# A change to a kernel

A Trainium2 kernel in raw Bass. Each change is traced through the code before it is run; then its result is given, and at the end why.

## The inputs

From the reference program:

~~~python
kernel_name = 'mk_prb_d1_jaxref_r4_01b6f6'
~~~

The reference program's inputs, by name, type and shape:

~~~text
L0_attn_X: float32 [8, 1024, 256]
L0_attn_W_Q: float32 [8, 256, 32]
L0_attn_W_K: float32 [8, 256, 32]
L0_attn_W_V: float32 [8, 256, 32]
L0_attn_W_G: float32 [256, 256]
L0_attn_W_O: float32 [256, 256]
L0_attn_gn_weight: float32 [256]
L0_attn_gn_bias: float32 [256]
L0_ffn_w_gate: float32 [704, 256]
L0_ffn_w_up: float32 [704, 256]
L0_ffn_w_down: float32 [256, 704]
~~~

## The kernel

This version passes the check below. Parts that the changes do not touch are left out, as marked.

~~~python
import math
from contextlib import ExitStack
import numpy as np
import concourse.bass as bass
from concourse import mybir
F32 = mybir.dt.float32
F16 = mybir.dt.float16
BF16 = mybir.dt.bfloat16
F32R = mybir.dt.float32r
ALU = mybir.AluOpType
ACT = mybir.ActivationFunctionType
AX_X = mybir.AxisListType.X
P = 128
B, S, D = 8, 1024, 256
H, HD = 8, 32
G = 2
HG = H // G
F = 704
FH = F // 2
CHUNKS = S // P
TILES = B * CHUNKS
KD = D // P
KF = -(-F // P)
FL = F - (KF - 1) * P
NW = 2 * F // P
BLOCK = 16
UNROLL = 4
EPS = 1e-5
SCALE_BASE = 128
GROW = 2.0**22 * 16 / 15
LEAST = 2.0**22 * (1 + 2.0**-7)
DOWN = 1 - 2.0**-23
def tables():
# ... lines 34 to 55 left out
    causal = np.tile((np.arange(P)[None, :] >= np.arange(P)[:, None])[:, None, :], (1, HG, 1))
    keep = np.tile(np.arange(TILES + 1)[None, :] % CHUNKS != 0, (P, 1))
    return dict(
        cos=cos, sin=sin, move=move.reshape(P, G * P), causal=causal.reshape(P, HG * P), keep=keep,
        ident=np.eye(P),
    )
def block_kernel(nc, x, w_q, w_k, w_v, w_g, w_o, gn_w, gn_b, w_gate, w_up, w_down, cos_d, sin_d,
# ... lines 63 to 65 left out
    with ExitStack() as ctx:
        def sb(name, shape, dt=F32):
            return ctx.enter_context(nc.sbuf_tensor(name, shape, dt))
        def sem(name):
            return ctx.enter_context(nc.semaphore(name))
        per_tile = {}
        def stage(name, ops=1):
            made = sem(name)
            per_tile[name] = ops
            return made
        def upto(name, n, ops=None):
            return n * per_tile[name] + (per_tile[name] if ops is None else ops)
        w_qkvg = sb("w_qkvg", [P, KD, 4 * D])
        w_out = sb("w_out", [P, KD, D])
        w_qkvg_hi = sb("w_qkvg_hi", [P, KD, 4 * D], F32R)
        w_qkvg_lo = sb("w_qkvg_lo", [P, KD, 4 * D], F32R)
        w_gu_hi = sb("w_gu_hi", [P, KD, 2 * F], F32R)
        w_gu_lo = sb("w_gu_lo", [P, KD, 2 * F], F32R)
        w_dn_hi = sb("w_dn_hi", [P, KF, D], F32R)
        w_dn_lo = sb("w_dn_lo", [P, KF, D], F32R)
        gnw = sb("gnw", [P, D])
        gnb = sb("gnb", [P, D])
# ... lines 88 to 92 left out
        ident = sb("ident", [P, P])
# ... lines 94 to 98 left out
        NBW = (NW * D + KD * F) // BLOCK
# ... lines 100 to 106 left out
        xn = sb("xn", [P, 2, D])
# ... lines 108 to 113 left out
        xq = sb("xq", [P, 2, D])
        xT = sb("xT", [P, 2 * KD, P])
        xT_hi = sb("xT_hi", [P, 2 * KD, P], F32R)
        xT_lo = sb("xT_lo", [P, 2 * KD, P], F32R)
# ... lines 118 to 120 left out
        val = sb("val", [P, 2, D])
        gate = sb("gate", [P, D])
        gate_w = sb("gate_w", [P, 2, D])
        gate_b = sb("gate_b", [P, 2, D])
        kT = sb("kT", [P, G, P])
        qT = sb("qT", [P, G, P])
        q_diag = sb("q_diag", [P, G, HG, P])
# ... lines 128 to 136 left out
        zT = sb("zT", [P, KD, P])
# ... lines 138 to 147 left out
        hT_hi = sb("hT_hi", [P, KF, P], F32R)
        hT_lo = sb("hT_lo", [P, KF, P], F32R)
        y_out = sb("y_out", [P, 2, D])
        bank = [ctx.enter_context(nc.psum_tensor(f"bank{i}", [P, 512], F32)) for i in range(8)]
        b_xT = b_zT = bank[0]
        b_qkT = b_kv = b_move = bank[1]
        b_qk = bank[2]
        b_s = [bank[2], bank[6]]
        b_vg = b_y = bank[3]
# ... lines 157 to 159 left out
        b_out = bank[7]
        w_landed = sem("w_landed")
        c_landed = sem("c_landed")
# ... lines 163 to 171 left out
        x_quant = stage("x_quant", 8)
# ... lines 173 to 176 left out
        centred = stage("centred", 3)
        normed = stage("normed", 5)
# ... lines 179 to 183 left out
        gates = stage("gates", 2)
        gn_rstd = stage("gn_rstd")
        h_divided = stage("h_divided")
        xT_low = stage("xT_low")
        hT_low = stage("hT_low", 2)
        v_copy = stage("v_copy")
        gate_silu = stage("gate_silu")
        silus = stage("silus", 2)
        qk_copy = stage("qk_copy", 2 + HG)
        z_copy = stage("z_copy")
        hT_copy = stage("hT_copy", 4)
        state_copy = stage("state_copy", HG)
        xT_copy = stage("xT_copy", 2)
# ... lines 197 to 199 left out
        x_turned = stage("x_turned")
        qk_ready = stage("qk_ready")
        vg_ready = stage("vg_ready")
        gu_ready = stage("gu_ready", 2)
# ... lines 204 to 206 left out
        s_ready = stage("s_ready", 2)
        kv_ready = stage("kv_ready")
        y_ready = stage("y_ready")
        moved = stage("moved")
        out_ready = stage("out_ready")
        def steps(eng, step):
            for i in range(-2, FIRST):
                step(i, i % UNROLL)
            steady = (TILES - 3 - FIRST) // UNROLL * UNROLL
            with eng.Fori(0, steady // UNROLL) as turn:
                for k in range(FIRST, FIRST + UNROLL):
                    step(turn * UNROLL + k, k % UNROLL, inside=True)
            for i in range(steady + FIRST, TILES + 1):
                step(i, i % UNROLL)
        def exists(n, inside):
            return inside or 0 <= n < TILES
        def blocks(ap):
            return ap.rearrange("p (b k) -> p b k", k=BLOCK)
        def heads(ap):
            return ap.rearrange("p (h d) -> p h d", d=HD)
        def pairs(ap):
            return ap.rearrange("p (n t) -> p n t", t=2)
        def spread(ap, k=BLOCK):
            return ap.unsqueeze(2).broadcast_to([P, ap.shape[1], k])
# ... lines 231 to 245 left out
        def _(sp):
            gate_tiles, rest = divmod(F, P)
            raw_gu = raw[:, 0:NW * D].rearrange("p (j d) -> p j d", d=D)
            sp.dma_start(raw_gu[:, 0:gate_tiles, :],
                         w_gate[0:gate_tiles * P, :].rearrange("(j p) d -> p j d", p=P)).then_inc(w_landed, 16)
            sp.dma_start(raw_gu[0:rest, gate_tiles, :], w_gate[gate_tiles * P:F, :]).then_inc(w_landed, 16)
            sp.dma_start(raw_gu[rest:P, gate_tiles, :], w_up[0:P - rest, :]).then_inc(w_landed, 16)
            sp.dma_start(raw_gu[:, gate_tiles + 1:NW, :],
                         w_up[P - rest:F, :].rearrange("(j p) d -> p j d", p=P)).then_inc(w_landed, 16)
            sp.dma_start(raw[:, NW * D:].rearrange("p (j f) -> p j f", f=F),
                         w_down.rearrange("(j p) f -> p j f", p=P)).then_inc(w_landed, 16)
            def load(n, slot, inside):
                if inside or n >= UNROLL:
                    sp.wait_ge(summed, upto("summed", n - UNROLL))
                if inside or n >= 1:
                    sp.wait_ge(loaded, upto("loaded", n - 1))
                sp.dma_start(x_in[:, slot, :], x_t[bass.ds(n * P, P), :]).then_inc(loaded, 16)
            def step(i, u, inside=False):
                if not inside and i == -2:
                    for n in range(3):
                        load(n, n, False)
                if exists(i - 1, inside):
                    sp.wait_ge(summed, upto("summed", i - 1))
                    if inside or i - 1 >= 1:
                        sp.wait_ge(stored, upto("stored", i - 2))
                    sp.dma_start(out_t[bass.ds((i - 1) * P, P), :], y_out[:, (u - 1) % 2, :]).then_inc(stored, 16)
                if inside or 0 <= i < TILES - 3:
                    load(i + 3, (u + 3) % UNROLL, inside)
            steps(sp, step)
            sp.wait_ge(stored, upto("stored", TILES - 1))
        @block.gpsimd
        def _(pool):
            pool.memset(q_diag[:], 0.0).then_inc(cleared, 1)
            pool.memset(state[:], 0.0).then_inc(cleared, 1)
            pool.memset(power[:], -0.5).then_inc(cleared, 1)
            pool.wait_ge(cleared, 3)
            def step(i, u, inside=False):
                if exists(i - 1, inside):
                    pool.wait_ge(h_quant, upto("h_quant", i - 1, 4))
                    pool.tensor_tensor(blocks(h_quot[:]), blocks(h[:, (u - 1) % 2, :]), spread(h_inv[:]),
                                       ALU.mult).then_inc(h_divided, 1)
                if exists(i, inside):
                    pool.wait_ge(rope, upto("rope", i))
                    if inside or i >= 2:
                        pool.wait_ge(kv_ready, upto("kv_ready", i - 2))
                    pool.tensor_tensor(qk[:, u % 2, :], qk_cos[:], qk_sin[:], ALU.add).then_inc(rope_add, 1)
                if exists(i - 1, inside):
                    pool.wait_ge(normed, upto("normed", i - 1, 2))
                    pool.tensor_tensor(y_rstd[:], y_var[:], power[:], ALU.pow).then_inc(gn_rstd, 1)
                if exists(i + 2, inside):
                    pool.wait_ge(norm, upto("norm", i + 2, 3))
                    pool.tensor_tensor(rstd[:], var_eps[:], power[:, 0:1], ALU.pow).then_inc(x_rstd, 1)
                if exists(i, inside):
                    pool.wait_ge(gate_silu, upto("gate_silu", i))
                    if not inside and i == 0:
                        pool.wait_ge(c_landed, 16 * CONSTS)
                    if inside or i >= 2:
                        pool.wait_ge(normed, upto("normed", i - 2))
                    pool.tensor_tensor(gate_w[:, u % 2, :], gate[:], gnw[:], ALU.mult).then_inc(gates, 1)
                    pool.tensor_tensor(gate_b[:, u % 2, :], gate[:], gnb[:], ALU.mult).then_inc(gates, 1)
                if exists(i + 2, inside):
                    pool.wait_ge(x_quant, upto("x_quant", i + 2, 4))
                    pool.tensor_tensor(blocks(x_quot[:]), blocks(xn[:, u % 2, :]), spread(x_inv[:]),
                                       ALU.mult).then_inc(x_divided, 1)
                if exists(i - 1, inside):
                    half = KF // 2
                    if inside or i >= 2:
                        pool.wait_ge(out_ready, upto("out_ready", i - 2))
                    for part in range(2):
                        ks = slice(part * half, (part + 1) * half)
                        pool.wait_ge(hT_copy, upto("hT_copy", i - 1, 2 * part + 2))
                        pool.tensor_tensor(hT_lo[:, ks, :], hT[:, ks, :], hT_hi[:, ks, :].bitcast(F32),
                                           ALU.subtract).then_inc(hT_low, 1)
                if exists(i + 1, inside):
                    pool.wait_ge(xT_copy, upto("xT_copy", i + 1))
                    if inside or i >= 0:
                        pool.wait_ge(gu_ready, upto("gu_ready", i))
                    pool.tensor_tensor(xT_lo[:], xT[:], xT_hi[:].bitcast(F32), ALU.subtract).then_inc(xT_low, 1)
            steps(pool, step)
        @block.vector
        def _(dve):
            dve.wait_ge(w_landed, 16 * 5)
            dve.tensor_reduce(w_inv[:], blocks(raw[:]), AX_X, ALU.max, apply_absolute_value=True).then_inc(w_ops, 1)
            dve.wait_ge(w_ops, 1)
            dve.tensor_scalar(w_scale[:], w_inv[:], 1.0 / 6.0, 1e-12, ALU.mult, ALU.max).then_inc(w_ops, 1)
            dve.wait_ge(w_ops, 2)
            dve.reciprocal(w_inv[:], w_scale[:]).then_inc(w_ops, 1)
            dve.wait_ge(w_ops, 3)
            dve.tensor_scalar(w_inv[:], w_inv[:], DOWN, None, ALU.mult).then_inc(w_ops, 1)
            dve.wait_ge(w_ops, 4)
            dve.tensor_tensor(blocks(w_quot[:]), blocks(raw[:]), spread(w_inv[:]), ALU.mult).then_inc(w_ops, 1)
            dve.wait_ge(w_abs, 1)
            dve.tensor_scalar(w_magic[:], w_magic[:], LEAST, None, ALU.max).then_inc(w_ops, 1)
            dve.wait_ge(w_ops, 6)
            dve.tensor_tensor(w_quot[:], w_quot[:], w_magic[:], ALU.add).then_inc(w_ops, 1)
            dve.wait_ge(w_ops, 7)
            dve.tensor_tensor(w_grid[:], w_quot[:], w_magic[:], ALU.subtract).then_inc(w_ops, 1)
            dve.wait_ge(w_ops, 8)
            dve.tensor_tensor(blocks(raw[:]), blocks(w_grid[:]), spread(w_scale[:]), ALU.mult).then_inc(w_ops, 1)
            dve.wait_ge(c_landed, 16 * CONSTS)
            dve.wait_ge(w_high, 1)
            dve.tensor_tensor(w_qkvg_lo[:], w_qkvg[:], w_qkvg_hi[:].bitcast(F32), ALU.subtract).then_inc(w_low, 1)
            for m, (hi, lo, src) in enumerate(weight_groups()):
                dve.wait_ge(w_high, m + 2)
                dve.tensor_tensor(lo, src, hi.bitcast(F32), ALU.subtract).then_inc(w_low, 1)
            def step(i, u, inside=False):
                here, last, ahead = exists(i, inside), exists(i - 1, inside), exists(i + 2, inside)
                v, w = (u - 1) % 2, (u + 2) % UNROLL
                hl = h[:, v, :]
                if last:
                    dve.wait_ge(y_ready, upto("y_ready", i - 1))
                    dve.tensor_reduce(y_mean[:], heads(b_y[:, 0:D]), AX_X, ALU.add).then_inc(centred, 1)
                    dve.wait_ge(h_mul, upto("h_mul", i - 1))
                    dve.tensor_reduce(h_max[:], blocks(hl), AX_X, ALU.max,
                                      apply_absolute_value=True).then_inc(h_quant, 1)
                    dve.wait_ge(centred, upto("centred", i - 1, 1))
                    dve.tensor_scalar(y_mean[:], y_mean[:], 1.0 / HD, None, ALU.mult).then_inc(centred, 1)
                    dve.wait_ge(h_quant, upto("h_quant", i - 1, 1))
                    dve.tensor_scalar(h_scale[:], h_max[:], 1.0 / 6.0, 1e-12, ALU.mult, ALU.max).then_inc(h_quant, 1)
                    dve.wait_ge(centred, upto("centred", i - 1, 2))
                    dve.tensor_tensor(heads(y_cent[:]), heads(b_y[:, 0:D]), spread(y_mean[:], HD),
                                      ALU.subtract).then_inc(centred, 1)
                    dve.wait_ge(h_quant, upto("h_quant", i - 1, 2))
                    dve.reciprocal(h_max[:], h_scale[:]).then_inc(h_quant, 1)
                if here:
                    dve.wait_ge(qk_ready, upto("qk_ready", i))
                    if not inside and i == 0:
                        dve.wait_ge(c_landed, 16 * CONSTS)
                    if inside or i >= 1:
                        dve.wait_ge(rope_add, upto("rope_add", i - 1))
                    dve.tensor_tensor(qk_cos[:], b_qk[:, :], cos[:], ALU.mult).then_inc(rope, 1)
                if last:
                    dve.wait_ge(h_quant, upto("h_quant", i - 1, 3))
                    if inside or i >= 2:
                        dve.wait_ge(h_divided, upto("h_divided", i - 2))
                    dve.tensor_scalar(h_inv[:], h_max[:], DOWN, None, ALU.mult).then_inc(h_quant, 1)
                if here:
                    dve.tensor_tensor(pairs(qk_sin[:]), pairs(b_qk[:, :])[:, :, ::-1], pairs(sin[:]),
                                      ALU.mult).then_inc(rope, 1)
                if ahead:
                    dve.wait_ge(loaded, upto("loaded", i + 2))
                    dve.bn_stats(stats[:], x_in[:, w, :]).then_inc(norm, 1)
                if last:
                    dve.wait_ge(squared, upto("squared", i - 1))
                    dve.tensor_reduce(y_var[:], heads(y_sq[:]), AX_X, ALU.add).then_inc(normed, 1)
                if ahead and last:
                    dve.wait_ge(norm, upto("norm", i + 2, 1))
                if last:
                    dve.wait_ge(normed, upto("normed", i - 1, 1))
                    dve.tensor_scalar(y_var[:], y_var[:], 1.0 / HD, EPS, ALU.mult, ALU.add).then_inc(normed, 1)
                if ahead:
                    if not last:
# ... lines 398 to 405 left out
                if here:
                    dve.wait_ge(silus, upto("silus", i, 1))
                    dve.tensor_tensor(h[:, u % 2, 0:FH], silu[:, 0, :], b_up[0][:, 0:FH], ALU.mult).then_inc(h_mul, 1)
                if last:
                    dve.wait_ge(h_quant, upto("h_quant", i - 1, 5))
                    dve.tensor_tensor(h_quot[:], h_quot[:], h_magic[:], ALU.add).then_inc(h_quant, 1)
                    dve.wait_ge(gn_rstd, upto("gn_rstd", i - 1))
                    dve.tensor_tensor(heads(y_cent[:]), heads(y_cent[:]), spread(y_rstd[:], HD),
                                      ALU.mult).then_inc(normed, 1)
                    dve.wait_ge(h_quant, upto("h_quant", i - 1, 6))
                    dve.tensor_tensor(h_grid[:], h_quot[:], h_magic[:], ALU.subtract).then_inc(h_quant, 1)
                    dve.wait_ge(normed, upto("normed", i - 1, 3))
                    dve.wait_ge(gates, upto("gates", i - 1))
                    dve.tensor_tensor(y_cent[:], y_cent[:], gate_w[:, v, :], ALU.mult).then_inc(normed, 1)
                    dve.wait_ge(h_quant, upto("h_quant", i - 1, 7))
                    if inside or i >= 2:
                        dve.wait_ge(h_turned, upto("h_turned", i - 2))
                    dve.tensor_tensor(blocks(hq[:]), blocks(h_grid[:]), spread(h_scale[:]),
                                      ALU.mult).then_inc(h_quant, 1)
                    dve.wait_ge(normed, upto("normed", i - 1, 4))
                    if inside or i >= 2:
                        dve.wait_ge(z_turned, upto("z_turned", i - 2))
                    dve.tensor_tensor(z[:], y_cent[:], gate_b[:, v, :], ALU.add).then_inc(normed, 1)
                if ahead:
                    dve.wait_ge(x_rstd, upto("x_rstd", i + 2))
                    if inside or i >= 0:
                        dve.wait_ge(x_turned, upto("x_turned", i))
                    dve.tensor_scalar(xn[:, w % 2, :], x_in[:, w, :], mean_var[:, 0:1], rstd[:],
                                      ALU.subtract, ALU.mult).then_inc(norm, 1)
                if here:
                    dve.wait_ge(silus, upto("silus", i, 2))
                    dve.tensor_tensor(h[:, u % 2, FH:F], silu[:, 1, :], b_up[1][:, 0:FH], ALU.mult).then_inc(h_mul, 1)
                if ahead:
                    dve.wait_ge(norm, upto("norm", i + 2))
                    dve.tensor_reduce(x_max[:], blocks(xn[:, w % 2, :]), AX_X, ALU.max,
                                      apply_absolute_value=True).then_inc(x_quant, 1)
                    dve.wait_ge(x_quant, upto("x_quant", i + 2, 1))
                    dve.tensor_scalar(x_scale[:], x_max[:], 1.0 / 6.0, 1e-12, ALU.mult, ALU.max).then_inc(x_quant, 1)
                    dve.wait_ge(x_quant, upto("x_quant", i + 2, 2))
                    dve.reciprocal(x_max[:], x_scale[:]).then_inc(x_quant, 1)
                    dve.wait_ge(x_quant, upto("x_quant", i + 2, 3))
                    dve.tensor_scalar(x_inv[:], x_max[:], DOWN, None, ALU.mult).then_inc(x_quant, 1)
                if here:
                    for g in range(G):
                        dve.wait_ge(s_ready, upto("s_ready", i, g + 1))
                        if g == 0 and (inside or i >= 1):
                            dve.wait_ge(y_ready, upto("y_ready", i - 1))
                        dve.tensor_tensor(probs[:, g, :], b_s[g][:, :], causal[:], ALU.mult).then_inc(masked, 1)
                if ahead:
                    dve.wait_ge(x_abs, upto("x_abs", i + 2))
                    dve.tensor_scalar(x_magic[:], x_magic[:], LEAST, None, ALU.max).then_inc(x_quant, 1)
                if here:
                    dve.wait_ge(kv_ready, upto("kv_ready", i))
                    if inside or i >= 1:
                        dve.wait_ge(state_copy, upto("state_copy", i - 1))
                        dve.wait_ge(moved, upto("moved", i - 1))
                    else:
                        dve.wait_ge(cleared, 3)
                    dve.tensor_tensor(state_kv[:], state[:], b_kv[:, 0:D], ALU.add).then_inc(kv_add, 1)
                if ahead:
                    dve.wait_ge(x_quant, upto("x_quant", i + 2, 5))
                    dve.tensor_tensor(x_quot[:], x_quot[:], x_magic[:], ALU.add).then_inc(x_quant, 1)
                if last:
                    dve.wait_ge(out_ready, upto("out_ready", i - 1))
                    if inside or i - 1 >= 2:
                        dve.wait_ge(stored, upto("stored", i - 3))
                    dve.tensor_tensor(y_out[:, v, :], b_out[:, 0:D], x_in[:, (u - 1) % UNROLL, :],
                                      ALU.add).then_inc(summed, 1)
                if ahead:
                    dve.wait_ge(x_quant, upto("x_quant", i + 2, 6))
                    dve.tensor_tensor(x_grid[:], x_quot[:], x_magic[:], ALU.subtract).then_inc(x_quant, 1)
                    dve.wait_ge(x_quant, upto("x_quant", i + 2, 7))
                    dve.tensor_tensor(blocks(xq[:, w % 2, :]), blocks(x_grid[:]), spread(x_scale[:]),
                                      ALU.mult).then_inc(x_quant, 1)
            steps(dve, step)
        @block.scalar
        def _(act):
            n = 0
            for c, src in enumerate((w_q, w_k, w_v)):
                for k in range(KD):
                    act.dma_start(
                        w_qkvg[:, k, c * D:(c + 1) * D].rearrange("p (h d) -> p h d", d=HD),
                        src[:, k * P:(k + 1) * P, :].rearrange("h p d -> p h d")).then_inc(c_landed, 16)
                    n += 1
            for dst, src in (
                (w_qkvg[:, :, 3 * D:4 * D], w_g.rearrange("(k p) d -> p k d", p=P)),
                (w_out[:], w_o.rearrange("(k p) d -> p k d", p=P)),
                (gnw[:], gn_w.rearrange("(a d) -> a d", a=1).broadcast_to([P, D])),
                (gnb[:], gn_b.rearrange("(a d) -> a d", a=1).broadcast_to([P, D])),
                (cos[:], cos_d), (sin[:], sin_d), (move[:], move_d.rearrange("p (g c) -> p g c", g=G)),
                (causal[:], causal_d), (keep[:], keep_d), (ident[:], ident_d),
            ):
                act.dma_start(dst, src).then_inc(c_landed, 16)
                n += 1
            assert n == CONSTS
            act.wait_ge(w_ops, 5)
            act.activation(w_magic[:], w_quot[:], ACT.Abs, scale=GROW).then_inc(w_abs, 1)
            act.wait_ge(c_landed, 16 * CONSTS)
            act.activation(w_qkvg_hi[:], w_qkvg[:], ACT.Copy).then_inc(w_high, 1)
            for m, (hi, lo, src) in enumerate(weight_groups()):
                act.wait_ge(w_turned, m + 1)
                act.activation(hi, src, ACT.Copy).then_inc(w_high, 1)
            def step(i, u, inside=False):
                here, last, ahead = exists(i, inside), exists(i - 1, inside), exists(i + 2, inside)
                if last:
                    act.wait_ge(centred, upto("centred", i - 1))
                    act.activation(y_sq[:], y_cent[:], ACT.Square).then_inc(squared, 1)
                if here:
                    act.wait_ge(vg_ready, upto("vg_ready", i))
                    if inside or i >= 2:
                        act.wait_ge(y_ready, upto("y_ready", i - 2))
                    act.activation(val[:, u % 2, :], b_vg[:, 0:D], ACT.Copy).then_inc(v_copy, 1)
                    if inside or i >= 1:
                        act.wait_ge(gates, upto("gates", i - 1))
                    act.activation(gate[:], b_vg[:, D:2 * D], ACT.Silu).then_inc(gate_silu, 1)
                if last:
                    act.wait_ge(h_divided, upto("h_divided", i - 1))
                    if inside or i >= 2:
                        act.wait_ge(h_quant, upto("h_quant", i - 2, 7))
                    act.activation(h_magic[:], h_quot[:], ACT.Abs, scale=GROW).then_inc(h_abs, 1)
                if here:
                    for k in range(2):
                        act.wait_ge(gu_ready, upto("gu_ready", i, k + 1))
                        if inside or i >= 1:
                            act.wait_ge(h_mul, upto("h_mul", i - 1, k + 1))
                        act.activation(silu[:, k, :], b_gate[k][:, 0:FH], ACT.Silu).then_inc(silus, 1)
                    act.wait_ge(qk_turned, upto("qk_turned", i))
                    if inside or i >= 1:
                        act.wait_ge(y_ready, upto("y_ready", i - 1))
                    else:
                        act.wait_ge(cleared, 3)
                    turned = b_qkT[:, :].rearrange("p (w g c) -> p w g c", w=2, g=G)
                    act.activation(kT[:], turned[:, 1], ACT.Copy).then_inc(qk_copy, 1)
                    for r in range(HG):
                        rows = slice(r * HD, (r + 1) * HD)
                        act.activation(q_diag[rows, :, r, :], turned[rows, 0], ACT.Copy).then_inc(qk_copy, 1)
                    act.activation(qT[:], turned[:, 0], ACT.Copy).then_inc(qk_copy, 1)
                if last:
                    half = KF // 2
                    if inside or i >= 2:
                        act.wait_ge(out_ready, upto("out_ready", i - 2))
                        act.wait_ge(hT_low, upto("hT_low", i - 2))
                    for part in range(2):
                        ks = slice(part * half, (part + 1) * half)
                        src = b_hT[part][:, 0:half * P].rearrange("p (k c) -> p k c", k=half)
                        act.wait_ge(h_turned, upto("h_turned", i - 1, part + 1))
                        act.activation(hT_hi[:, ks, :], src, ACT.Copy).then_inc(hT_copy, 1)
                        act.activation(hT[:, ks, :], src, ACT.Copy).then_inc(hT_copy, 1)
                    act.wait_ge(z_turned, upto("z_turned", i - 1))
                    act.activation(zT[:], b_zT[:, 0:D].rearrange("p (k c) -> p k c", k=KD), ACT.Copy).then_inc(z_copy, 1)
                if ahead:
                    act.wait_ge(x_divided, upto("x_divided", i + 2))
                    act.activation(x_magic[:], x_quot[:], ACT.Abs, scale=GROW).then_inc(x_abs, 1)
                if exists(i + 1, inside):
                    act.wait_ge(x_turned, upto("x_turned", i + 1))
                    if inside or i >= 0:
                        act.wait_ge(gu_ready, upto("gu_ready", i))
                        act.wait_ge(xT_low, upto("xT_low", i))
                    src = b_xT[:, :].rearrange("p (k c) -> p k c", k=2 * KD)
                    act.activation(xT_hi[:], src, ACT.Copy).then_inc(xT_copy, 1)
                    act.activation(xT[:], src, ACT.Copy).then_inc(xT_copy, 1)
                if here:
                    act.wait_ge(moved, upto("moved", i))
                    for r in range(HG):
                        rows = slice(r * HD, (r + 1) * HD)
                        at = lambda t: t[:, 0:D].rearrange("p (g c) -> p g c", g=G)[rows, :, rows]
                        act.activation(at(state), at(b_move), ACT.Copy,
                                       scale=keep[rows, bass.ds(i + 1, 1)]).then_inc(state_copy, 1)
            steps(act, step)
        @block.tensor
        def _(pe):
            pe.wait_ge(c_landed, 16 * CONSTS)
            pe.wait_ge(w_ops, W_STEPS)
            m = 0
            def group(sources):
                nonlocal m
                if m >= 8:
                    pe.wait_ge(w_low, m - 6)
                for j, src in enumerate(sources):
                    ins = pe.transpose(bank[m % 8][0:src.shape[1], j * P:(j + 1) * P], src, ident[:])
                ins.then_inc(w_turned, 1)
                m += 1
            for k in range(KD):
# ... lines 589 to 594 left out
            pe.wait_ge(w_low, 1 + W_GROUPS)
            def product(out, hi, lo, w_hi, w_lo, k, start=False, stop=False):
                pe.matmul(out, hi[:, k], w_hi[:, k], start=start, stop=False)
                pe.matmul(out, hi[:, k], w_lo[:, k], start=False, stop=False)
                return pe.matmul(out, lo[:, k], w_hi[:, k], start=False, stop=stop)
            def step(i, u, inside=False):
                here, last = exists(i, inside), exists(i - 1, inside)
                if here:
                    pe.wait_ge(xT_copy, upto("xT_copy", i))
                    if inside or i >= 1:
                        pe.wait_ge(masked, upto("masked", i - 1, 1))
                    pe.wait_ge(xT_low, upto("xT_low", i))
                    for k in range(KD):
                        ins = product(b_qk[:, :], xT_hi, xT_lo, w_qkvg_hi[:, :, 0:2 * D], w_qkvg_lo[:, :, 0:2 * D],
                                      k, start=k == 0, stop=k == KD - 1)
                    ins.then_inc(qk_ready, 1)
                    if last:
                        pe.wait_ge(centred, upto("centred", i - 1))
                    for k in range(KD):
                        ins = product(b_vg[:, :], xT_hi, xT_lo, w_qkvg_hi[:, :, 2 * D:], w_qkvg_lo[:, :, 2 * D:],
                                      k, start=k == 0, stop=k == KD - 1)
                    ins.then_inc(vg_ready, 1)
                    for half in range(2):
                        if half == 0 and (inside or i >= 2):
                            pe.wait_ge(hT_copy, upto("hT_copy", i - 2))
                        if half == 1 and last:
                            pe.wait_ge(masked, upto("masked", i - 1, 2))
                        if half == 1 and (inside or i >= 2):
                            pe.wait_ge(summed, upto("summed", i - 2))
                        for dst, c in ((b_gate[half], half * FH), (b_up[half], F + half * FH)):
                            for k in range(KD):
                                ins = product(dst[:, 0:FH], xT_hi[:, KD:], xT_lo[:, KD:], w_gu_hi[:, :, c:c + FH],
                                              w_gu_lo[:, :, c:c + FH], k, start=k == 0, stop=k == KD - 1)
                        ins.then_inc(gu_ready, 1)
                    pe.wait_ge(rope_add, upto("rope_add", i))
                    if inside or i >= 1:
                        pe.wait_ge(state_copy, upto("state_copy", i - 1))
                    for k in range(2 * G):
                        ins = pe.transpose(b_qkT[:, k * P:(k + 1) * P], qk[:, u % 2, k * P:(k + 1) * P], ident[:])
                    ins.then_inc(qk_turned, 1)
                if last:
                    pe.wait_ge(h_quant, upto("h_quant", i - 1))
                    for part in range(2):
                        if here and part == 0:
                            pe.wait_ge(silus, upto("silus", i, 1))
                        if here and part == 1:
                            pe.wait_ge(h_mul, upto("h_mul", i, 1))
                        for j in range(KF // 2):
                            at = min((part * (KF // 2) + j) * P, F - P)
                            ins = pe.transpose(b_hT[part][:, j * P:(j + 1) * P], hq[:, at:at + P], ident[:])
                        ins.then_inc(h_turned, 1)
                if here:
                    pe.wait_ge(qk_copy, upto("qk_copy", i))
                    for g in range(G):
                        if g == 1:
                            pe.wait_ge(silus, upto("silus", i, 2))
                        pe.matmul(b_s[g][:, :], kT[:, g, :], q_diag[:, g].rearrange("p h c -> p (h c)"),
                                  start=True, stop=True).then_inc(s_ready, 1)
                if last:
                    pe.wait_ge(normed, upto("normed", i - 1))
                    if here:
                        pe.wait_ge(xT_copy, upto("xT_copy", i))
                    for k in range(KD):
                        ins = pe.transpose(b_zT[:, k * P:(k + 1) * P], z[:, k * P:(k + 1) * P], ident[:])
                    ins.then_inc(z_turned, 1)
                if here:
                    pe.wait_ge(v_copy, upto("v_copy", i))
                    for g in range(G):
                        cols = slice(g * P, (g + 1) * P)
                        ins = pe.matmul(b_kv[:, cols], qk[:, u % 2, D + g * P:D + (g + 1) * P],
                                        val[:, u % 2, cols], start=True, stop=True)
                    ins.then_inc(kv_ready, 1)
                if exists(i + 1, inside):
                    pe.wait_ge(x_quant, upto("x_quant", i + 1))
                    if last:
                        pe.wait_ge(z_copy, upto("z_copy", i - 1))
                    for j in range(2 * KD):
                        src = (xn if j < KD else xq)[:, (u + 1) % 2, (j % KD) * P:(j % KD + 1) * P]
                        ins = pe.transpose(b_xT[:, j * P:(j + 1) * P], src, ident[:])
                    ins.then_inc(x_turned, 1)
                if last:
                    pe.wait_ge(z_copy, upto("z_copy", i - 1))
                    if here:
                        pe.wait_ge(h_mul, upto("h_mul", i))
                    for k in range(KD):
                        pe.matmul(b_out[:, 0:D], zT[:, k, :], w_out[:, k, :], start=k == 0, stop=False)
                    pe.wait_ge(hT_copy, upto("hT_copy", i - 1))
                    pe.wait_ge(hT_low, upto("hT_low", i - 1))
                    for k in range(KF):
                        lo = P - FL if k == KF - 1 else 0
                        ins = product(b_out[:, 0:D], hT_hi[lo:P], hT_lo[lo:P], w_dn_hi[lo:P], w_dn_lo[lo:P],
                                      k, stop=k == KF - 1)
                    ins.then_inc(out_ready, 1)
                if here:
                    pe.wait_ge(masked, upto("masked", i))
                    pe.wait_ge(gate_silu, upto("gate_silu", i))
                    if inside or i >= 1:
                        pe.wait_ge(state_copy, upto("state_copy", i - 1))
                    for g in range(G):
                        cols = slice(g * P, (g + 1) * P)
                        pe.matmul(b_y[:, cols], qT[:, g, :], state[:, cols], start=True, stop=False)
                        for r in range(HG):
                            cols = slice((g * HG + r) * HD, (g * HG + r + 1) * HD)
                            ins = pe.matmul(b_y[:, cols], probs[:, g, r * P:(r + 1) * P], val[:, u % 2, cols],
                                            start=False, stop=r == HG - 1)
                    ins.then_inc(y_ready, 1)
                    pe.wait_ge(kv_add, upto("kv_add", i))
                    for g in range(G):
                        cols = slice(g * P, (g + 1) * P)
                        ins = pe.matmul(b_move[:, cols], move[:, g, :], state_kv[:, cols], start=True, stop=True)
                    ins.then_inc(moved, 1)
            steps(pe, step)
FIRST = 3
CONSTS = 3 * KD + 10
W_STEPS = 9
W_GROUPS = KD * (-(-2 * F // 512)) + 2 * KD
_INS = ["L0_attn_X", "L0_attn_W_Q", "L0_attn_W_K", "L0_attn_W_V", "L0_attn_W_G", "L0_attn_W_O",
        "L0_attn_gn_weight", "L0_attn_gn_bias", "L0_ffn_w_gate", "L0_ffn_w_up", "L0_ffn_w_down"]
def kernel(**inputs):
# ... lines 714 to 716 left out
    from concourse.bass_utils import run_bass_kernel_spmd as _run
    nc = _bacc.Bacc("TRN2", target_bir_lowering=False, num_devices=1)
    arrays, args = {}, []
    for name in _INS:
# ... lines 721 to 723 left out
    for name, a in arrays.items():
        args.append(nc.dram_tensor(name, a.shape, _mybir.dt.from_np(a.dtype), kind="ExternalInput").ap())
    args.append(nc.dram_tensor("out_0_dram", (B, S, D), _mybir.dt.float32, kind="ExternalOutput").ap())
# ... lines 727 to 730 left out
~~~

## The check

Each version is built for the chip and then run in the instruction-level simulator with its race detector on. The run must end, and the outputs must be finite and agree with the reference within bounds. A version can fail by a data race, a semaphore race, a deadlock, NaN or inf, wrong values, a read of memory that it has not written, or a refusal by the build. The simulator fills memory that was never written with NaN and refuses most reads of bytes that still belong to an earlier tile.

## Change 1, to the kernel above

~~~diff
--- before.py
+++ after.py
@@ -295,18 +295,15 @@
                 if exists(i + 2, inside):
                     pool.wait_ge(norm, upto("norm", i + 2, 3))
                     pool.tensor_tensor(rstd[:], var_eps[:], power[:, 0:1], ALU.pow).then_inc(x_rstd, 1)
-                if exists(i, inside):
-                    pool.wait_ge(gate_silu, upto("gate_silu", i))
-                    if not inside and i == 0:
-                        pool.wait_ge(c_landed, 16 * CONSTS)
-                    if inside or i >= 2:
-                        pool.wait_ge(normed, upto("normed", i - 2))
-                    pool.tensor_tensor(gate_w[:, u % 2, :], gate[:], gnw[:], ALU.mult).then_inc(gates, 1)
-                    pool.tensor_tensor(gate_b[:, u % 2, :], gate[:], gnb[:], ALU.mult).then_inc(gates, 1)
                 if exists(i + 2, inside):
                     pool.wait_ge(x_quant, upto("x_quant", i + 2, 4))
                     pool.tensor_tensor(blocks(x_quot[:]), blocks(xn[:, u % 2, :]), spread(x_inv[:]),
                                        ALU.mult).then_inc(x_divided, 1)
+                if exists(i + 1, inside):
+                    pool.wait_ge(xT_copy, upto("xT_copy", i + 1))
+                    if inside or i >= 0:
+                        pool.wait_ge(vg_ready, upto("vg_ready", i))
+                    pool.tensor_tensor(xT_lo[:], xT[:], xT_hi[:].bitcast(F32), ALU.subtract).then_inc(xT_low, 1)
                 if exists(i - 1, inside):
                     half = KF // 2
                     if inside or i >= 2:
@@ -316,11 +313,14 @@
                         pool.wait_ge(hT_copy, upto("hT_copy", i - 1, 2 * part + 2))
                         pool.tensor_tensor(hT_lo[:, ks, :], hT[:, ks, :], hT_hi[:, ks, :].bitcast(F32),
                                            ALU.subtract).then_inc(hT_low, 1)
-                if exists(i + 1, inside):
-                    pool.wait_ge(xT_copy, upto("xT_copy", i + 1))
-                    if inside or i >= 0:
-                        pool.wait_ge(gu_ready, upto("gu_ready", i))
-                    pool.tensor_tensor(xT_lo[:], xT[:], xT_hi[:].bitcast(F32), ALU.subtract).then_inc(xT_low, 1)
+                if exists(i, inside):
+                    pool.wait_ge(gate_silu, upto("gate_silu", i))
+                    if not inside and i == 0:
+                        pool.wait_ge(c_landed, 16 * CONSTS)
+                    if inside or i >= 2:
+                        pool.wait_ge(normed, upto("normed", i - 2))
+                    pool.tensor_tensor(gate_w[:, u % 2, :], gate[:], gnw[:], ALU.mult).then_inc(gates, 1)
+                    pool.tensor_tensor(gate_b[:, u % 2, :], gate[:], gnb[:], ALU.mult).then_inc(gates, 1)
             steps(pool, step)
         @block.vector
         def _(dve):
@@ -510,14 +510,6 @@
                 if last:
                     act.wait_ge(centred, upto("centred", i - 1))
                     act.activation(y_sq[:], y_cent[:], ACT.Square).then_inc(squared, 1)
-                if here:
-                    act.wait_ge(vg_ready, upto("vg_ready", i))
-                    if inside or i >= 2:
-                        act.wait_ge(y_ready, upto("y_ready", i - 2))
-                    act.activation(val[:, u % 2, :], b_vg[:, 0:D], ACT.Copy).then_inc(v_copy, 1)
-                    if inside or i >= 1:
-                        act.wait_ge(gates, upto("gates", i - 1))
-                    act.activation(gate[:], b_vg[:, D:2 * D], ACT.Silu).then_inc(gate_silu, 1)
                 if last:
                     act.wait_ge(h_divided, upto("h_divided", i - 1))
                     if inside or i >= 2:
@@ -539,7 +531,23 @@
                     for r in range(HG):
                         rows = slice(r * HD, (r + 1) * HD)
                         act.activation(q_diag[rows, :, r, :], turned[rows, 0], ACT.Copy).then_inc(qk_copy, 1)
+                if here:
+                    act.wait_ge(vg_ready, upto("vg_ready", i))
+                    if inside or i >= 2:
+                        act.wait_ge(y_ready, upto("y_ready", i - 2))
+                    act.activation(val[:, u % 2, :], b_vg[:, 0:D], ACT.Copy).then_inc(v_copy, 1)
+                    if inside or i >= 1:
+                        act.wait_ge(gates, upto("gates", i - 1))
+                    act.activation(gate[:], b_vg[:, D:2 * D], ACT.Silu).then_inc(gate_silu, 1)
                     act.activation(qT[:], turned[:, 0], ACT.Copy).then_inc(qk_copy, 1)
+                if exists(i + 1, inside):
+                    act.wait_ge(x_turned, upto("x_turned", i + 1))
+                    if inside or i >= 0:
+                        act.wait_ge(vg_ready, upto("vg_ready", i))
+                        act.wait_ge(xT_low, upto("xT_low", i))
+                    src = b_xT[:, :].rearrange("p (k c) -> p k c", k=2 * KD)
+                    act.activation(xT_hi[:], src, ACT.Copy).then_inc(xT_copy, 1)
+                    act.activation(xT[:], src, ACT.Copy).then_inc(xT_copy, 1)
                 if last:
                     half = KF // 2
                     if inside or i >= 2:
@@ -556,14 +564,6 @@
                 if ahead:
                     act.wait_ge(x_divided, upto("x_divided", i + 2))
                     act.activation(x_magic[:], x_quot[:], ACT.Abs, scale=GROW).then_inc(x_abs, 1)
-                if exists(i + 1, inside):
-                    act.wait_ge(x_turned, upto("x_turned", i + 1))
-                    if inside or i >= 0:
-                        act.wait_ge(gu_ready, upto("gu_ready", i))
-                        act.wait_ge(xT_low, upto("xT_low", i))
-                    src = b_xT[:, :].rearrange("p (k c) -> p k c", k=2 * KD)
-                    act.activation(xT_hi[:], src, ACT.Copy).then_inc(xT_copy, 1)
-                    act.activation(xT[:], src, ACT.Copy).then_inc(xT_copy, 1)
                 if here:
                     act.wait_ge(moved, upto("moved", i))
                     for r in range(HG):
@@ -608,12 +608,6 @@
                         ins = product(b_qk[:, :], xT_hi, xT_lo, w_qkvg_hi[:, :, 0:2 * D], w_qkvg_lo[:, :, 0:2 * D],
                                       k, start=k == 0, stop=k == KD - 1)
                     ins.then_inc(qk_ready, 1)
-                    if last:
-                        pe.wait_ge(centred, upto("centred", i - 1))
-                    for k in range(KD):
-                        ins = product(b_vg[:, :], xT_hi, xT_lo, w_qkvg_hi[:, :, 2 * D:], w_qkvg_lo[:, :, 2 * D:],
-                                      k, start=k == 0, stop=k == KD - 1)
-                    ins.then_inc(vg_ready, 1)
                     for half in range(2):
                         if half == 0 and (inside or i >= 2):
                             pe.wait_ge(hT_copy, upto("hT_copy", i - 2))
@@ -632,6 +626,27 @@
                     for k in range(2 * G):
                         ins = pe.transpose(b_qkT[:, k * P:(k + 1) * P], qk[:, u % 2, k * P:(k + 1) * P], ident[:])
                     ins.then_inc(qk_turned, 1)
+                    if last:
+                        pe.wait_ge(centred, upto("centred", i - 1))
+                    for k in range(KD):
+                        ins = product(b_vg[:, :], xT_hi, xT_lo, w_qkvg_hi[:, :, 2 * D:], w_qkvg_lo[:, :, 2 * D:],
+                                      k, start=k == 0, stop=k == KD - 1)
+                    ins.then_inc(vg_ready, 1)
+                if exists(i + 1, inside):
+                    pe.wait_ge(x_quant, upto("x_quant", i + 1))
+                    if inside or i >= 2:
+                        pe.wait_ge(z_copy, upto("z_copy", i - 2))
+                    for j in range(2 * KD):
+                        src = (xn if j < KD else xq)[:, (u + 1) % 2, (j % KD) * P:(j % KD + 1) * P]
+                        ins = pe.transpose(b_xT[:, j * P:(j + 1) * P], src, ident[:])
+                    ins.then_inc(x_turned, 1)
+                if here:
+                    pe.wait_ge(qk_copy, upto("qk_copy", i, 1 + HG))
+                    for g in range(G):
+                        if g == 1:
+                            pe.wait_ge(silus, upto("silus", i, 2))
+                        pe.matmul(b_s[g][:, :], kT[:, g, :], q_diag[:, g].rearrange("p h c -> p (h c)"),
+                                  start=True, stop=True).then_inc(s_ready, 1)
                 if last:
                     pe.wait_ge(h_quant, upto("h_quant", i - 1))
                     for part in range(2):
@@ -643,17 +658,10 @@
                             at = min((part * (KF // 2) + j) * P, F - P)
                             ins = pe.transpose(b_hT[part][:, j * P:(j + 1) * P], hq[:, at:at + P], ident[:])
                         ins.then_inc(h_turned, 1)
-                if here:
-                    pe.wait_ge(qk_copy, upto("qk_copy", i))
-                    for g in range(G):
-                        if g == 1:
-                            pe.wait_ge(silus, upto("silus", i, 2))
-                        pe.matmul(b_s[g][:, :], kT[:, g, :], q_diag[:, g].rearrange("p h c -> p (h c)"),
-                                  start=True, stop=True).then_inc(s_ready, 1)
                 if last:
                     pe.wait_ge(normed, upto("normed", i - 1))
-                    if here:
-                        pe.wait_ge(xT_copy, upto("xT_copy", i))
+                    if exists(i + 1, inside):
+                        pe.wait_ge(xT_copy, upto("xT_copy", i + 1))
                     for k in range(KD):
                         ins = pe.transpose(b_zT[:, k * P:(k + 1) * P], z[:, k * P:(k + 1) * P], ident[:])
                     ins.then_inc(z_turned, 1)
@@ -664,14 +672,6 @@
                         ins = pe.matmul(b_kv[:, cols], qk[:, u % 2, D + g * P:D + (g + 1) * P],
                                         val[:, u % 2, cols], start=True, stop=True)
                     ins.then_inc(kv_ready, 1)
-                if exists(i + 1, inside):
-                    pe.wait_ge(x_quant, upto("x_quant", i + 1))
-                    if last:
-                        pe.wait_ge(z_copy, upto("z_copy", i - 1))
-                    for j in range(2 * KD):
-                        src = (xn if j < KD else xq)[:, (u + 1) % 2, (j % KD) * P:(j % KD + 1) * P]
-                        ins = pe.transpose(b_xT[:, j * P:(j + 1) * P], src, ident[:])
-                    ins.then_inc(x_turned, 1)
                 if last:
                     pe.wait_ge(z_copy, upto("z_copy", i - 1))
                     if here:
@@ -679,13 +679,17 @@
                     for k in range(KD):
                         pe.matmul(b_out[:, 0:D], zT[:, k, :], w_out[:, k, :], start=k == 0, stop=False)
                     pe.wait_ge(hT_copy, upto("hT_copy", i - 1))
-                    pe.wait_ge(hT_low, upto("hT_low", i - 1))
-                    for k in range(KF):
-                        lo = P - FL if k == KF - 1 else 0
-                        ins = product(b_out[:, 0:D], hT_hi[lo:P], hT_lo[lo:P], w_dn_hi[lo:P], w_dn_lo[lo:P],
-                                      k, stop=k == KF - 1)
+                    lows = [slice(0, P)] * (KF - 1) + [slice(P - FL, P)]
+                    for k, rows in enumerate(lows):
+                        pe.matmul(b_out[:, 0:D], hT_hi[rows, k], w_dn_hi[rows, k], start=False, stop=False)
+                        pe.matmul(b_out[:, 0:D], hT_hi[rows, k], w_dn_lo[rows, k], start=False, stop=False)
+                    for k, rows in enumerate(lows):
+                        if k % (KF // 2) == 0:
+                            pe.wait_ge(hT_low, upto("hT_low", i - 1, k // (KF // 2) + 1))
+                        ins = pe.matmul(b_out[:, 0:D], hT_lo[rows, k], w_dn_hi[rows, k], start=False, stop=k == KF - 1)
                     ins.then_inc(out_ready, 1)
                 if here:
+                    pe.wait_ge(qk_copy, upto("qk_copy", i))
                     pe.wait_ge(masked, upto("masked", i))
                     pe.wait_ge(gate_silu, upto("gate_silu", i))
                     if inside or i >= 1:
~~~

### Trace

1. The diff, hunk by hunk.
- Pool: `gates` moves to the end of the step. The `xT_lo` subtract moves before `hT_lo` and waits `vg_ready` instead of `gu_ready`.
- ACT: the `val` and `gate` copies (bank 3) move between the `q_diag` copies and the `qT` copy (bank 1).
- ACT: `xT_hi`/`xT` (bank 0) move ahead of the hT copies and wait `vg_ready(i)`.
- PE: the `b_vg` product moves after the qk transposes.
- PE: the `b_xT` transposes of tile i+1 move up behind it and wait `z_copy(i-2)`.
- PE: the scores move before the h transposes and wait only `upto("qk_copy", i, 1 + HG)`.
- PE: the z transposes wait `xT_copy(i+1)`, under `if last` and `exists(i + 1)`.
- PE: the down product is split into hi and low passes, with partial `hT_low` waits.
- PE: the full `qk_copy` wait goes in front of the y matmuls.

2. Is `xT_hi` overwritten too early? The readers for tile i on PE are now qk, gate/up, then vg, and `vg_ready` is on the last vg matmul. The Trainium skill's TensorE page states that matmuls complete in program order, so `vg_ready(i)` covers all three. ACT waits it plus `xT_low(i)`, and Pool waits it before `xT_lo`. The waits suffice.

3. Bank 0. The PE step i begins with `xT_copy(i)`, so the old `b_xT` has been read. The z transposes of tile i-2 ran in PE step i-1, and their reader signals `z_copy(i-2)`, which is waited for i >= 2. At i=1 and below no z transpose has run. The z transposes of tile i-1 wait `xT_copy(i+1)`. At i=TILES-1=63 there is no tile 64, and the `b_xT` of tile 63 was read by `xT_copy(63)`, waited at the top. Bank 0 is ordered throughout.

4. Bank 3. The vg product waits `centred(i-1)`, all three ops, so both DVE reads of `b_y` are over. The y matmuls wait `gate_silu(i)`, and kv waited `v_copy(i)`. `gate` is rewritten only after `gates(i-1)`, `val` after `y_ready(i-2)`. Nothing is left open on bank 3.

5. Is there a cycle of waits?
- At i=1, ACT's `gates(0)` comes from the end of Pool step 0. That needs `hT_copy` only for an existing tile i-1, and `xT_copy(1)`, which ACT made in step 0.
- In a middle step, say 10, ACT `xT_copy(11)` needs `x_turned(11)`. PE needs `x_quant(11)`, finished at the end of DVE step 9, which needs `out_ready(8)` from PE step 9.
- ACT's x_magic in step 10 waits `x_divided(12)`, which Pool now issues before its wait on `xT_copy(11)`. DVE reaches `x_quant(12,4)` after `h_mul(10)` and `normed(9)`, and these need `gates(9)` of the previous Pool step.
- PE `z_turned(9)` needs `normed(9)` and `xT_copy(11)`, both reachable.
- In the prologue, `x_quant(1)` needs `x_abs(1)` in ACT step -1. That follows `xT_copy(0)`, from `x_turned(0)`, from `x_quant(0)` of DVE step -2.

No cycle appears.

6. The split down product. KF=6, FL=64, and `lows` is five times rows 0:128, then 64:128. `hT_low` counts 1 and 2 are waited at k=0 and k=3, matching `ks` 0:3 and 3:6. Only the first zT matmul has start, and the last low matmul has stop. The sum gets the same terms, and the operands are legal.

7. The scores. `qk_copy` counts 2+HG=6 per tile: kT 1, `q_diag` 4, `qT` 1. The first five cover exactly what the scores read. `b_s[0]` is bank 2, whose rope reads finished before `rope_add(i)`. `b_s[1]` is bank 6 and waits `silus(i,2)`. The operands are ready.

8. The full wait used to stand before everything after the scores, so what else leaned on it? `b_qkT = b_kv = b_move = bank[1]`. The `qT` copy reads `turned[:, 0]`, columns 0:256 of bank 1. The kv matmuls write `b_kv[:, cols]` for g=0,1, the same columns 0:256. The question is whether `qT(i)` is ordered before kv(i).

9. In a middle step, i=10, PE passes the z block before kv and waits `xT_copy(11)`. ACT issues that copy after the `qT` copy on a strict FIFO queue. So an indirect wait protects bank 1 here.

10. At i=0, `last` is false, so the h and z blocks, with their `xT_copy(1)` wait, do not run. The PE waits between `qk_turned(0)` and kv(0) are:
- for vg, none (`last` is false);
- for the x transposes, `x_quant(1)`;
- for the scores, `qk_copy` >= 5 and `silus` >= 2;
- for kv, `pe.wait_ge(v_copy, upto("v_copy", i))`, value 1.

ACT in step 0 issues kT, four `q_diag`, `val` (v_copy=1), `gate` with `gate_silu`, then `qT` (`qk_copy`=6). Nothing holds kv(0) for the sixth count. `v_copy` is signalled two activations before `qT` ends.

11. Could another engine close it? `x_quant(1)` comes from DVE step -1, which does not follow the `qT` of tile 0. `silus` precedes `qT`. `pe.wait_ge(qk_copy, upto("qk_copy", i))` now stands before the y matmuls, after kv. ACT itself has no wait against `kv_ready` before `qT`. The read and the write are therefore unordered. Once `v_copy` arrives, PE can write bank 1 while ACT is still in the Silu or in the `qT` read. The Trainium skill's PSUM page makes a TensorE write and a ScalarE access to one bank and quadrant at once a collision, and here even the bytes are the same.

12. The last tile, i=63, has the same gap: `exists(64)` is false, so the z block waits only `normed(62)`, and kv(63) again has only `v_copy(63)`. Lateness of `normed` or `h_quant` gives no ordering with `qT(63)`.

13. Weighing. Overwritten q columns would also spoil `qT` and the values. For tile 0, though, `qT` multiplies the zero state, so the values there may stay right, and the race is what is met first. The missing order at tile 0 depends on no left-out line: the aliases, the counts and both instruction streams are printed. The forecast is a data race on bank 1 between the `qT` copy and the kv matmuls in step 0, with the same gap in step 63.

Verdict before the run: it fails with a data race (chance of passing: 4 in 100).

### Result

The version failed with a data race.

~~~text
PsumBankConflict: PSUM bank conflict (core 0): PE WRITE(bank1) and the earlier Activation READ(bank1) both use PSUM bank 1, partitions 0-31, and nothing orders them: the earlier instruction is Activation instruction #42 and engine PE is only synchronized with Activation instructions through #40.
Prior Instruction I-2003 : ACT Activation out=[dt.float32@qT_set:[[256, 128], [1, 256]]] in=[dt.float32@bank1_set:[[512, 128], [1, 256]], 0, 1, 0] func=ActivationFunctionType.Copy  update:S[qk_copy]++1
Current Instruction I-2804 :  PE Matmult wait:S[v_copy]>=1 out=[dt.float32@bank1_set:[[512, 128], [1, 128]]] in=[dt.float32@val_set:[[512, 128], [1, 128]], dt.float32@qk_set+256:[[1024, 128], [1, 128]]] start_tensor_calc=True stop_tensor_calc=True tile_size=(128, 128) tile_position=(0, 0) 
~~~

## Trying a fix

Step 10 found this: the message's bank1 READ, Activation #42, is the `qT` copy; #40 is the `val` copy behind `v_copy` >= 1; I-2804 is kv's first matmul. The full `qk_copy` wait must precede kv, which covers tiles 0 and 63 and still leaves the scores early.

~~~diff
--- before.py
+++ after.py
@@ -668,4 +668,5 @@
                 if here:
                     pe.wait_ge(v_copy, upto("v_copy", i))
+                    pe.wait_ge(qk_copy, upto("qk_copy", i))
                     for g in range(G):
                         cols = slice(g * P, (g + 1) * P)
~~~

Count 6(i+1) of `qk_copy` puts the `qT` read before kv in every step, first and last included. The new wait needs only `vg_ready(i)`, `gates(i-1)` and earlier ACT work, none of which follows kv(i) on PE, so no cycle arises. The later wait becomes redundant but harmless. The run stopped in step 0, so a fault in a later step could still have been hidden; the recounted bank orders show none. Chance of passing: 90 in 100.

The patched version passed the check.

The pass confirms that the kv matmuls with the full `qk_copy` wait are ordered for the whole run, the first and last tiles included; the patched version was not run on a chip. The patch cures the fault. It gives up only kv starting before the `qT` copy has ended, beside the gate Silu or the `qT` copy, and leaves the wait before the y matmuls redundant. The forecast's recount of bank orders rests in part on the left-out banks of `b_gate`, `b_up` and `b_hT`. No hunk was tested alone.

## Why change 1 failed

The deciding rule is that two engines may not touch one PSUM bank and quadrant unordered; it comes from the Trainium skill's PSUM page and the message. Before the change, the full `qk_copy` wait in front of the scores protected kv. By that page a chip is exposed too: an overlap raises `PSUM_COLLISION` and spoils reads. Without exact overlap, `qT` could still read kv data; at tile 0 the zero `state` masks that, at tile 63 it need not (not run).

The trace in hindsight. Steps 8 to 11 decided it, and they hold: shared columns of bank 1, indirect cover by `xT_copy(i+1)` in middle steps, none at tile 0. They rested on no left-out line. The cover of bank 6 by `silus` in step 7 did, since the banks of `b_gate` and `b_up` are not printed. The patched version keeps every hunk of the change, so its pass settles the doubts of steps 2 to 7 for the checker, the split down product of step 6 included. The gap of step 12 at tile 63 is real by the code, but the failing run stopped in step 0 and never reached it; the same added wait closes it.

To carry over. When a wait is narrowed to a partial count and its full form moved later, list every access between the two places that conflicts with the uncounted instructions, by PSUM bank and quadrant or by SBUF bytes, and test the first and last trips, where conditional blocks that gave indirect order drop out.
